# A change to a kernel

A Trainium2 kernel in raw Bass. Each change is traced through the code before it is run; then its result is given, and at the end why.

## The inputs

The reference program's inputs, by name, type and shape:

~~~text
x: float32 [50000, 128]
src: int32 [25000]
dst: int32 [25000]
edge_attr_128: float32 [25000, 128]
edge_type_8: int32 [25000]
edge_weight: float32 [25000]
L0_gnn_w1a: float32 [128, 64]
L0_gnn_b1a: float32 [64]
L0_gnn_w1b: float32 [64, 64]
L0_gnn_b1b: float32 [64]
L0_gnn_w2a: float32 [64, 256]
L0_gnn_b2a: float32 [256]
L0_gnn_w2b: float32 [256, 256]
L0_gnn_b2b: float32 [256]
L0_gnn_wl: float32 [256, 128]
L0_gnn_bl: float32 [128]
L1_gnn_bases: float32 [4, 128, 128]
L1_gnn_w_comp: float32 [8, 4]
L2_gnn_W: float32 [128, 128]
L2_gnn_bias: float32 [128]
L3_gnn_W: float32 [3, 128, 128]
L3_gnn_att_src: float32 [3, 128]
L3_gnn_att_dst: float32 [3, 128]
L3_gnn_W_e: float32 [3, 128, 128]
L3_gnn_att_edge: float32 [3, 128]
L3_gnn_bias: float32 [3, 128]
L3_gnn_ln_gamma: float32 [3, 128]
L3_gnn_ln_beta: float32 [3, 128]
~~~

## The kernel

This version passes the check below. Parts that the changes do not touch are left out, as marked.

~~~python
from contextlib import ExitStack
import numpy as np
import concourse.bass as bass
from concourse import mybir
F32 = mybir.dt.float32
I32 = mybir.dt.int32
BF16 = mybir.dt.bfloat16
ALU = mybir.AluOpType
ACT = mybir.ActivationFunctionType
AXX = mybir.AxisListType.X
N = 50000
E = 25000
D = 128
H = 64
CE = 127
G4 = 4
ROWP = 100
CHUNKS = 2 * ROWP
USED = -(-E // CE)
AG = CHUNKS // G4
SLOTS = 128 * CHUNKS
GN = 128 * G4
DG = -(-N // GN)
NPAD = DG * GN
XW = D + 4
# ... lines 26 to 35 left out
NR = 3
XR = 6
L = 3
NODES = L * DG
# ... lines 40 to 52 left out
def gat_plan():
    plan, at, n = [], 0.0, 0
    for layer in range(L):
# ... lines 56 to 58 left out
        begun, first, a, open_to, end = at, len(plan), 0, 0, AG + (5 if last else 4)
# ... lines 60 to 95 left out
def wait(eng, sem, value):
    if not isinstance(value, int) or value > 0:
        eng.wait_ge(sem, value)
class Chain:
    def __init__(self, eng, sem, per):
        self.eng, self.sem, self.per, self.j = eng, sem, per, per
# ... lines 102 to 116 left out
class Net:
# ... lines 118 to 120 left out
    def scope(self, phase):
        ctx = ExitStack()
        nc = self.nc
        def sb(name, shape, dt=F32):
            return ctx.enter_context(nc.sbuf_tensor(f"{phase}_{name}", shape, dt))
        def ps(name, shape=(128, 512)):
            return ctx.enter_context(nc.psum_tensor(f"{phase}_{name}", list(shape), F32))
        sems = []
        def sem(name):
            sems.append(nc.alloc_semaphore(name=f"{phase}_{name}"))
            return sems[-1]
# ... lines 132 to 135 left out
        return ctx, sb, ps, sem
    def part(self, name):
        mem = ExitStack()
        nc = self.nc
        def sb(n, shape, dt=F32):
            return mem.enter_context(nc.sbuf_tensor(f"{name}_{n}", shape, dt))
        def ps(n, shape=(128, 512)):
            return mem.enter_context(nc.psum_tensor(f"{name}_{n}", list(shape), F32))
        return mem, sb, ps
    def allocate(self, ctx):
        nc = self.nc
        self.begun = ctx.enter_context(nc.semaphore("begun"))
        self.got = ctx.enter_context(nc.semaphore("got"))
        self.x_copied = ctx.enter_context(nc.semaphore("x_copied"))
        def sb(name, shape, dt=F32):
            return ctx.enter_context(nc.sbuf_tensor(name, shape, dt))
        def dram(name, rows, width, dt=F32):
            return nc.dram_tensor(name, (rows, width), dt, kind="Internal").ap()
        self.ident = sb("ident", [128, 128])
# ... lines 155 to 161 left out
        self.end = sb("end", [ROWP, 256])
# ... lines 163 to 172 left out
        self.eps = sb("eps", [128, 1])
# ... lines 174 to 185 left out
    def allocate_early(self, ctx):
        nc = self.nc
        def sb(name, shape, dt=F32):
            return ctx.enter_context(nc.sbuf_tensor(name, shape, dt))
# ... lines 190 to 212 left out
    def hold(self, eng, *waits):
        waits = [(sem, v if isinstance(v, int) else eng.to_reg(v)) for sem, v in waits]
        eng.wait_ge(self.begun, 1)
        for sem, value in waits:
# ... lines 217 to 223 left out
    def weights_parts(self, sb, ps, sem):
# ... lines 225 to 231 left out
        p_t = ps("p_t"); p_w = ps("p_w"); p_c = ps("p_c"); p_x = ps("p_x"); mean2 = sb("mean2", [128, 6]); even = sem("even")
# ... lines 233 to 268 left out
        def fill(pool):
            nc.gpsimd.memset(self.ident[:], 0.0).then_inc(ready, 1)
            nc.gpsimd.memset(ones[:], 1.0).then_inc(ready, 1)
            nc.gpsimd.memset(self.eps[:], EPS).then_inc(ready, 1)
            nc.gpsimd.memset(spread[:, 3, :], 0.0).then_inc(zeroed, 1)
            nc.gpsimd.memset(begin[:], 0.0).then_inc(self.begun, 1)
# ... lines 275 to 280 left out
        def fold(dve):
# ... lines 282 to 310 left out
            nc.vector.tensor_scalar(self.wgam[:], self.ident[:], -1.0 / D, gcol[:, 2:3], ALU.add, ALU.mult).then_inc(kept, 1)
            dve.wait_ge(made, 1)
            nc.vector.tensor_copy(self.wc[:].rearrange("p a b -> p (a b)"), p_w[:, 0:2 * D]).then_inc(kept, 1)
            nc.vector.tensor_tensor(self.bc[:], p_w[:, 2 * D:3 * D], self.bc[:], ALU.add).then_inc(kept, 1)
# ... lines 315 to 335 left out
        def turn(pe):
# ... lines 337 to 342 left out
            nc.tensor.transpose(p_x[:, 3 * D:4 * D], wgr[:], self.ident[:]).then_inc(turned, 1)
# ... lines 344 to 360 left out
    def segments_parts(self, sb, ps, sem):
# ... lines 362 to 377 left out
        halves = lambda x: x.rearrange("p (j k) -> p j k", j=2)
# ... lines 379 to 412 left out
        def tell(pool):
# ... lines 414 to 420 left out
            nc.gpsimd.memset(self.end[:], 0.0).then_inc(told, 1)
            nc.gpsimd.memset(start[:], 0.0).then_inc(told, 1)
            nc.gpsimd.memset(self.startneg[:], 0.0).then_inc(told, 1)
        def find(dve):
            count = [0]
            def after(ins):
                count[0] += 1
                ins.then_inc(v, 1)
                dve.wait_ge(v, count[0])
# ... lines 430 to 435 left out
            nc.vector.tensor_scalar(halves(row[:, 1])[:, :, 1:128], cur, float(N - 1), None, ALU.min).then_inc(dst_row, 1)
# ... lines 437 to 442 left out
            nc.vector.tensor_tensor(at(start), cur, halves(dstf[:, 0:RE]), ALU.not_equal).then_inc(v, 1)
            nc.vector.tensor_tensor(at(self.end), cur, halves(dstf[:, 2:RE + 2]), ALU.not_equal).then_inc(v, 1)
            nc.vector.tensor_copy(halves(row[:, 0])[:, :, 1:128], halves(raw[:, 0])).then_inc(v, 1)
            nc.vector.tensor_copy(halves(row[:, 3])[:, :, 1:128], halves(wr[:])).then_inc(v, 1)
            nc.vector.tensor_copy(halves(row[:, 4])[:, :, 1:128], halves(raw[:, 1])).then_inc(v, 1)
            count[0] += 5
            dve.wait_ge(v, count[0])
            nc.vector.tensor_scalar(self.notend[:], self.end[:], -1.0, 1.0, ALU.mult, ALU.add).then_inc(v, 1)
            nc.vector.tensor_scalar(self.startneg[:], start[:], -BIG, None, ALU.mult).then_inc(v, 1)
            nc.vector.tensor_scalar(halves(row[:, 2])[:, :, 1:128], cur, float(-FAR), None, ALU.add).then_inc(v, 1)
            nc.vector.tensor_tensor(tmp[:], self.end[:], pos[:], ALU.mult).then_inc(v, 1)
# ... lines 454 to 507 left out
    def phase_start(self):
        nc = self.nc
        ctx, sb, ps, sem = self.scope("st")
        with ctx:
            w_load, w_store, w_fill, w_fold, w_turn, ready = self.weights_parts(sb, ps, sem)
            g_load, g_store, g_fill, g_find, g_turn = self.segments_parts(sb, ps, sem)
# ... lines 514 to 558 left out
    def slot_gathers(self, pool, ring, sem, arrived, turned, taken):
        nc, a = self.nc, self.a
        mapped = sem("g_mapped")
        begun = self.dense_begun
        done = [0]
        def after_ticks(ops):
            wait(pool, begun, min(done[0] // PACE + 1, DG))
# ... lines 566 to 612 left out
    def norm_apply(self, out, rows, rs, nb, tiles=range(G4)):
        for j in tiles:
            last = self.nc.scalar.activation(out[:, j, :], rows[:, j, :], ACT.Identity,
                                             bias=nb[:, j:j + 1], scale=rs[:, j:j + 1])
# ... lines 617 to 619 left out
    def dense_part(self, block, sem, pool_program):
        nc, a = self.nc, self.a
        mem, sb, ps = self.part("de")
        with mem:
# ... lines 624 to 676 left out
            def _(pe):
                def step(k, u):
# ... lines 679 to 721 left out
                    if live(k, u, 7, DG):
                        pe.wait_ge(s["act_x3t"], i - 6)
                        wait(pe, s["act_h0"], i - 7)
                        self.gat_rows(x3t, p_h, 0).then_inc(s["pe_h0"], 1)
                steps(pe, DG, 7, step, 3)
            @block.scalar
            def _(act):
                def step(k, u):
# ... lines 730 to 738 left out
                    if live(k, u, 1, DG):
# ... lines 740 to 742 left out
                        nc.scalar.activation(ht[:], p_b[:, 0:256], ACT.Relu, bias=self.b1b2[:]).then_inc(s["act_b"], 1)
# ... lines 744 to 756 left out
                    if live(k, u, 6, DG):
                        w = (u - 6) % UN
                        act.wait_ge(s["dve_ss2"], i - 5)
                        nc.scalar.activation(sd2[:, w], ss2[:, w], ACT.Sqrt, bias=self.eps[:], scale=1.0 / D).then_inc(s["act_sd2"], 1)
                    if live(k, u, 0, DG):
                        act.wait_ge(s["pe_a"], i + 1)
                        wait(act, s["pe_b"], i)
                        nc.scalar.activation(ha[:], p_a[:, 0:256], ACT.Relu, bias=self.b1a2[:]).then_inc(s["act_a"], 1)
# ... lines 765 to 769 left out
                    if live(k, u, 3, DG):
                        w = (u - 3) % UN
                        act.wait_ge(s["dve_inv"], i - 2)
                        nc.scalar.activation(rs[:, w], inv[:, w], ACT.Sqrt).then_inc(s["act_rs"], 1)
                    if live(k, u, 5, DG):
# ... lines 775 to 778 left out
                        nc.scalar.activation(x3[:, w % 2], v[:, w % 2], ACT.Square).then_inc(s["act_sq"], 1)
# ... lines 780 to 872 left out
        for w, sem in enumerate(sems):
# ... lines 874 to 879 left out
    def gin1_part(self, block, sem, xs, arrived, turned, taken):
        nc, a = self.nc, self.a
        mem, sb, ps = self.part("g1")
        with mem:
# ... lines 884 to 962 left out
            def _(act):
                def step(k, u):
                    i = UN * k + u
                    if live(k, u, 3, AG):
                        act.wait_ge(s["pe_a"], i - 2)
                        wait(act, s["pe_b"], i - 3)
                        nc.scalar.activation(ha[:], p_a[0:H, :], ACT.Relu, bias=self.b1a[:]).then_inc(s["act_a"], 1)
                    if live(k, u, 4, AG):
                        act.wait_ge(s["pe_b"], i - 3)
                        act.wait_ge(s["dve_b"], i - 3)
                        nc.scalar.activation(self.hidden(i - 4), p_b[0:H, :], ACT.Relu, bias=self.b1b[:]).then_inc(s["act_b"], 1)
# ... lines 974 to 977 left out
                def after(ins):
                    count[0] += 1
                    ins.then_inc(s["mix"], 1)
                    dve.wait_ge(s["mix"], count[0])
# ... lines 982 to 1037 left out
    def phase_dense_gin1(self):
        nc = self.nc
        ctx, sb, ps, sem = self.scope("dg")
# ... lines 1041 to 1047 left out
    def phase_gin2(self):
        nc = self.nc
        ctx, sb, ps, sem = self.scope("g2")
        with ctx:
# ... lines 1052 to 1157 left out
            def _(act):
                def step(k, u):
                    i = UN * k + u
                    def rectify(t):
                        if live(k, u, 3, AG):
                            act.wait_ge(s["pe_c"], 2 * (i - 3) + t + 1)
                            wait(act, s["pe_o"], i - 4)
                            nc.scalar.activation(hh[:, (u - 3) % 2, t, :], (p_c0, p_c1)[t][:], ACT.Relu,
                                                 bias=self.b2a[:, t:t + 1]).then_inc(s["act_c"], 1)
# ... lines 1167 to 1175 left out
                    if live(k, u, 6, AG):
                        w = (u - 6) % UN
                        act.wait_ge(s["dve_inv"], i - 5)
                        nc.scalar.activation(rs[:, w], inv[:, w], ACT.Sqrt).then_inc(s["act_rs"], 1)
# ... lines 1180 to 1183 left out
                    if i == term_steps[3] + 3:
                        act.wait_ge(fin, 2)
                        nc.scalar.activation(self.dis[:], tmp[:, 1, :], ACT.Sqrt).then_inc(root, 1)
# ... lines 1187 to 1191 left out
                def after(ins):
                    count[0] += 1
                    ins.then_inc(mix, 1)
                    dve.wait_ge(mix, count[0])
# ... lines 1196 to 1289 left out
    def phase_rgcn(self):
        nc = self.nc
        ctx, sb, ps, sem = self.scope("rg")
        with ctx:
# ... lines 1294 to 1365 left out
            def _(act):
                def step(k, u):
# ... lines 1368 to 1406 left out
                    if live(k, u, 6, AG):
# ... lines 1408 to 1410 left out
                        nc.scalar.activation(sd[:, w], ss[:, w], ACT.Sqrt, bias=self.eps[:], scale=1.0 / D).then_inc(s["act_sd"], 1)
# ... lines 1412 to 1420 left out
                    if live(k, u, 5, AG):
# ... lines 1422 to 1424 left out
                        nc.scalar.activation(sq[:, w % 2], r[:, w], ACT.Square).then_inc(s["act_sq"], 1)
# ... lines 1426 to 1429 left out
            def _(dve):
                parts = Chain(dve, sem("parts"), 4)
                def step(k, u):
# ... lines 1433 to 1464 left out
                    if live(k, u, 6, AG):
                        w = (u - 6) % UN
                        dve.wait_ge(s["act_sd"], i - 5)
# ... lines 1468 to 1480 left out
                    if live(k, u, 5, AG):
                        w = (u - 5) % UN
                        dve.wait_ge(s["act_sq"], i - 4)
                        wait(dve, s["act_sd"], i - 5 - UN + 1)
                        nc.vector.tensor_reduce(ss[:, w], sq[:, w % 2], AXX, ALU.add).then_inc(s["dve_ss"], 1)
                written_out(AG, 8, step)
    def gat_rows(self, xt, p_h, layer, tiles=range(G4)):
        for j in tiles:
            last = self.nc.tensor.matmul(p_h[:, j // 2, (j % 2) * XW:(j % 2 + 1) * XW], xt[:, j * D:(j + 1) * D],
                                         self.wx[:, layer, :], start=True, stop=True)
        return last
    def mean_squares(self, p_q, sq):
        for j in range(G4):
            last = self.nc.tensor.matmul(p_q[:, j:j + 1], sq[:, j * D:(j + 1) * D], self.mean_col[:], start=True, stop=True)
        return last
    def over(self, col, width):
        return col.rearrange("p (c o) -> p c o", o=1).to_broadcast([128, col.shape[1], width])
    def gat_rows_out(self, rows, p_h, inv=None, half=(0, 1)):
        for b in half:
            t = p_h[:, b, 0:2 * XW].rearrange("p (b f) -> p b f", b=2)
            if inv is None:
                last = self.nc.vector.tensor_copy(rows[:, 2 * b:2 * b + 2, :], t)
            else:
                last = self.nc.vector.tensor_tensor(rows[:, 2 * b:2 * b + 2, :], t, self.over(inv[:, 2 * b:2 * b + 2], XW), ALU.mult)
        return last
# ... lines 1506 to 1510 left out
    def phase_gcn(self):
        nc = self.nc
        ctx, sb, ps, sem = self.scope("gc")
        with ctx:
# ... lines 1515 to 1523 left out
            names = ("pe_t", "dve_s", "pe_g", "dve_b", "dve_v", "act_sq", "dve_ss", "act_sd", "dve_rs", "act_x3",
# ... lines 1525 to 1555 left out
            def _(pe):
                def step(k, u):
                    i = UN * k + u
                    if live(k, u, 1, AG):
                        f, w = (u - 1) % UN, (u - 1) % 2
                        self.hold(pe, (garr[f], self.ring_rows(k + (0 if u < 1 else 1), i - 1)), (s["dve_s"], i - 2))
                        for j in range(G4):
                            t = nc.tensor.transpose(p_t[:, w, j * D:(j + 1) * D], ring[:, f, j, :], self.ident[:])
                        t.then_inc(s["pe_t"], 1)
                    if live(k, u, 7, AG):
                        self.hold(pe, (s["act_x3"], i - 6), (s["act_x"], i - 7))
                        for j in range(G4):
                            t = nc.tensor.transpose(p_x[:, j * D:(j + 1) * D], x3[:, (u - 7) % UN, j, :], self.ident[:])
# ... lines 1569 to 1576 left out
                    if live(k, u, 7, AG):
                        pe.wait_ge(s["act_x"], i - 6)
                        wait(pe, s["act_h"], i - 7)
                        self.gat_rows(x3t, p_h, 0).then_inc(s["pe_h"], 1)
                written_out(AG, 7, step)
            @block.scalar
            def _(act):
                def step(k, u):
                    i = UN * k + u
                    if live(k, u, 5, AG):
# ... lines 1587 to 1589 left out
                        nc.scalar.activation(sd[:, w], ss[:, w], ACT.Sqrt, bias=self.eps[:], scale=1.0 / D).then_inc(s["act_sd"], 1)
# ... lines 1591 to 1611 left out
                    if live(k, u, 4, AG):
# ... lines 1613 to 1615 left out
                        nc.scalar.activation(sq[:, u % 2], v[:, w], ACT.Square).then_inc(s["act_sq"], 1)
                written_out(AG, 8, step)
            @block.vector
            def _(dve):
                def step(k, u):
# ... lines 1621 to 1646 left out
                    if live(k, u, 5, AG):
                        w = (u - 5) % UN
                        dve.wait_ge(s["act_sd"], i - 4)
                        wait(dve, s["act_x3"], i - 5 - UN + 1)
                        nc.vector.reciprocal(rs[:, w], sd[:, w]).then_inc(s["dve_rs"], 1)
                    if live(k, u, 4, AG):
                        w = u % UN
                        dve.wait_ge(s["act_sq"], i - 3)
                        wait(dve, s["act_sd"], i - 4 - UN + 1)
                        nc.vector.tensor_reduce(ss[:, w], sq[:, u % 2], AXX, ALU.add).then_inc(s["dve_ss"], 1)
                written_out(AG, 5, step)
    def phase_gats(self):
        nc = self.nc
        plan = gat_plan()
        ctx, sb, ps, sem = self.scope("t")
        with ctx:
            nh = sb("nh", [128, NR, G4, XW]); nnt = sb("nnt", [D, 2, GN]); nsq = sb("nsq", [D, 2, GN])
            nsd = sb("nsd", [128, 2, G4]); ninv = sb("ninv", [128, 2, G4])
            ah = sb("ah", [128, NR, G4, XW]); fl = sb("fl", [128, UN, GN], BF16)
            tt = sb("tt", [D, 2, GN]); ant = sb("ant", [D, 2, GN]); asq = sb("asq", [D, 2, GN])
            asd = sb("asd", [128, 2, G4]); ainv = sb("ainv", [128, 2, G4])
            own = sb("own", [128, CHUNKS]); fill = sb("fill", [ROWP, 256]); base = sb("base", [ROWP, 256])
            ownend = sb("ownend", [ROWP, 256]); lo = sb("lo", [ROWP, 256]); tm = sb("tm", [ROWP, 256])
            fwd = sb("fwd", [ROWP, 256]); bwd = sb("bwd", [ROWP, 256]); mx = sb("mx", [ROWP, 256]); ex = sb("ex", [ROWP, 2, 256])
            edge = sb("edge", [1, 2, ROWP + 1]); in2 = sb("in2", [ROWP, 2]); one = sb("one", [1, 128])
            run0 = edge[:, 1]; runf = sb("runf", [1, ROWP + 1]); runb = sb("runb", [1, ROWP + 1])
# ... lines 1673 to 1679 stand in the diff
            got = [sem(f"got{b}") for b in range(len(BATCHES))]
            hn = sb("hn", [128, 2, 3, G4, XW])
            nhn, ahn = hn[:, 0], hn[:, 1]
            held = hn[:].rearrange("p a b j f -> p (a b) (j f)")[:, :, 0:GN].rearrange("p r (j f) -> p r j f", f=D)
# ... lines 1684 to 1690 left out
            xa_bet, xa_y, xa_sq, xa_ss, xa_sd, xa_inv, xa_act, xa_dve = (
                sem(n) for n in ("xa_bet", "xa_y", "xa_sq", "xa_ss", "xa_sd", "xa_inv", "xa_act", "xa_dve"))
            pe_nt, act_nt, act_nq, pe_nq, pe_nh, dve_ninv, dve_nhn = (
                sem(n) for n in ("pe_nt", "act_nt", "act_nq", "pe_nq", "pe_nh", "dve_ninv", "dve_nhn"))
# ... lines 1695 to 1700 stand in the diff
            idp = self.ident[0:ROWP, 0:ROWP]
            halves = lambda x: x.rearrange("q (p j) -> q j p", j=2)
# ... lines 1703 to 1714 stand in the diff
            n_item = lambda k: 0 <= k < DG
            a_item = lambda k: 0 <= k < AG
            block = ctx.enter_context(nc.Block())
            first_tick = [min(t for t, (n, a, w) in enumerate(plan) if w is not None and w[0] == layer) - 2 for layer in range(L)]
            piece_tick = {}
            for t, (n, a, w) in enumerate(plan):
                if w is not None and w[1] is not None:
                    piece_tick.setdefault((w[0], w[1]), t)
            def after_items(layer, b, count):
                seen, t, what, value = 0, first_tick[layer], "nodes", 0
                while seen < count and t < piece_tick[layer, b] - 2:
                    n, a, w = plan[t]
                    if n is not None and n < NODES:
                        seen, what, value = seen + 1, "nodes", n + 1
                    if a is not None and a[1] <= AG:
                        seen = seen + 1
                        if n is None and a[1] > 0:
# ... lines 1732 to 1763 left out
            def _(sp):
                def nodes(i):
                    if i < NODES:
                        layer, g = divmod(i, DG)
                        wait(sp, pe_nt, i - NR + 1)
                        if layer > 0:
                            sp.wait_ge(nout[(i - DG) % 3], 16 * ((i - DG) // 3 + 1))
                        sp.dma_start(nh[:, i % NR], self.nodes(self.th[layer], 0, g)).then_inc(narr[i % NR], 16)
                    if FIRST2 <= i - 1 < NODES:
# ... lines 1773 to 1775 left out
                    if 0 <= i - 4 < FIRST2:
                        layer, g = divmod(i - 4, DG)
                        sp.wait_ge(dve_nhn, i - 4 + 1)
                        sp.dma_start(self.nodes(self.th[layer + 1], 0, g), nhn[:, (i - 4) % 3]).then_inc(nout[(i - 4) % 3], 16)
                    if FIRST2 <= i - 5 < NODES:
# ... lines 1781 to 1785 left out
                def load(layer, g):
                    s = layer * AG + g
                    wait(sp, dve_aw, s - NR + 1)
                    if layer > 0:
                        sp.wait_ge(aout[(s - AG) % 3], 16 * ((s - AG) // 3 + 1))
                    sp.dma_start(ah[:, s % NR], self.slots(self.th[layer], 0, g)).then_inc(aarr[s % NR], 16)
                    wait(sp, dve_as, s - UN + 1)
# ... lines 1793 to 1814 left out
                for n, a, w in plan:
                    if n is not None:
                        nodes(n)
                    if a is not None:
                        sums(*a)
                for u in range(XR):
                    sp.wait_ge(xout[u], 16 * ((DG - u + XR - 1) // XR))
                    sp.wait_ge(xput[u], 16 * sum(len(self.filled(g)) for g in range(u, AG, XR)))
            @block.tensor
            def _(pe):
                def nodes(i):
# ... lines 1826 to 1840 stand in the diff
                            if k < 2:
                                pe.wait_ge(dve_nhn, FIRST2)
                            wait(pe, xn_y, k - 1)
                            for j in range(G4):
                                t = nc.tensor.matmul(p_nh[:, k % 2, j * D:(j + 1) * D], nnt[:, g % 2, j * D:(j + 1) * D], self.wgam[:],
# ... lines 1846 to 1853 stand in the diff
                        s = layer * AG + g
                        pe.wait_ge(dve_aw, s + 1)
                        wait(pe, dve_as, s)
                        for j in range(G4):
                            t = nc.tensor.transpose(p_at[:, j * D:(j + 1) * D], msg(g * G4 + j), self.ident[:])
                        t.then_inc(pe_at, 1)
                    if 0 <= i - 3 < AG:
                        g = i - 3
# ... lines 1862 to 1868 stand in the diff
                                pe.wait_ge(dve_ahn, SLOT2)
                            wait(pe, xa_y, g - 1)
                            for j in range(G4):
                                t = nc.tensor.matmul(p_ah[:, g % 2, j * D:(j + 1) * D], ant[:, s % 2, j * D:(j + 1) * D], self.wgam[:],
                                                     start=True, stop=True)
                            t.then_inc(pe_ah, 1)
                        else:
                            wait(pe, dve_ahn, s)
                            self.gat_rows(ant[:, s % 2], p_ah, layer + 1).then_inc(pe_ah, 1)
                def own_weights(layer, part):
                    k = layer * LAYER_K
                    if part == 0:
                        pe.wait_ge(dve_k, k + 1)
                        for n, x in enumerate((self.att_s[:, :, 2], own[:])):
                            for j in range(2):
                                t = nc.tensor.transpose(p_w[0:ROWP, n * 256 + j * 128:n * 256 + (j + 1) * 128], halves(x)[:, j, :], self.ident[:])
                        t.then_inc(pe_k, 1)
                    if part == 1:
                        pe.wait_ge(dve_k, k + 2)
                        nc.tensor.transpose(p_w[0:1, 0:ROWP], fill[:, 0:1], idp).then_inc(pe_k, 1)
                    if part == 2:
                        pe.wait_ge(dve_k, k + 3)
                        nc.tensor.matmul(p_w[0:ROWP, 128:129], run0[0:1, 1:ROWP + 1], one[0:1, 0:1], start=True, stop=True).then_inc(pe_k, 1)
                def weights(layer, b, part):
                    r0, r1 = BATCHES[b]
                    nr = r1 - r0
                    rows, idr = slice(r0, r1), self.ident[r0:r1, r0:r1]
                    seen = layer * LAYER_K + OWN_K + BATCH_K * b + part
                    if part == 0:
# ... lines 1898 to 1901 left out
                        for j in range(2):
                            t = nc.tensor.matmul(p_w[rows, j * 128:(j + 1) * 128],
                                                 halves(self.msgs[:, :, D])[:, j, rows], self.ident[:], start=True, stop=True)
                        t.then_inc(pe_k, 1)
                    if part == 1:
                        pe.wait_ge(dve_k, seen)
                        nc.tensor.transpose(p_w[0:1, 256:256 + nr], fwd[rows, 255:256], idr)
                        nc.tensor.transpose(p_w[0:1, 384:384 + nr], bwd[rows, 0:1], idr).then_inc(pe_k, 1)
                    if part == 2:
                        pe.wait_ge(dve_k, seen)
                        nc.tensor.matmul(p_w[rows, 0:1], runf[0:1, r0:r1], one[0:1, 0:1], start=True, stop=True)
                        nc.tensor.matmul(p_w[rows, 1:2], runb[0:1, r0 + 1:r1 + 1], one[0:1, 0:1], start=True, stop=True).then_inc(pe_k, 1)
                    if part == 3 and b > 0:
                        pe.wait_ge(dve_k, seen)
                        nc.tensor.transpose(p_w[0:1, 8:8 + nr], mx[rows, 0:1], idr).then_inc(m_out, 1)
                    if part == 4:
                        pe.wait_ge(dve_k, seen)
                        nc.tensor.transpose(p_w[0:1, 256:256 + nr], fwd[rows, 255:256], idr)
                        nc.tensor.transpose(p_w[0:1, 384:384 + nr], bwd[rows, 0:1], idr).then_inc(pe_k, 1)
                    if part == 5:
                        pe.wait_ge(dve_k, seen)
                        nc.tensor.matmul(p_w[rows, 0:1], runs[0:1, r0:r1], one[0:1, 0:1], start=True, stop=True)
                        nc.tensor.matmul(p_w[rows, 1:2], runq[0:1, r0 + 1:r1 + 1], one[0:1, 0:1], start=True, stop=True).then_inc(pe_k, 1)
                    if part == 6:
                        pe.wait_ge(dve_k, seen)
                        if b > 0:
                            nc.tensor.transpose(p_w[0:1, 400:400 + nr], fwd[rows, 0:1], idr)
                        for n, x in enumerate((ex[rows, 0], ex[rows, 1], fwd[rows])):
                            for j in range(2):
                                t = nc.tensor.transpose(p_w[:, (2 * n + j) * 64:(2 * n + j) * 64 + nr], x[:, j * 128:(j + 1) * 128], idr)
                        t.then_inc(pe_k, 1)
                    if part == 7 and b > 0:
                        pe.wait_ge(fac_in, NB * layer + b)
                        nc.tensor.matmul(p_w[:, 508:509], one[0:1, :], fac[:], start=True, stop=True).then_inc(fac_pe, 1)
                for n, a, w in plan:
                    if n is not None:
                        nodes(n)
                    if a is not None:
                        sums(*a)
                    if w is not None:
                        if w[1] is None:
# ... lines 1943 to 1946 left out
            def _(act):
                def node_square(k):
                    act.wait_ge(xn_y, k + 1)
                    wait(act, xn_ss, k)
                    nc.scalar.activation(sqy[:, 0], xn[:, k % XR], ACT.Square).then_inc(xn_sq, 1)
                def node_root(k):
                    act.wait_ge(xn_ss, k + 1)
                    wait(act, xn_inv, k - 2)
                    nc.scalar.activation(sdn[:, k % 3], ssn[:, k % 3], ACT.Sqrt, bias=self.eps[:], scale=1.0 / D).then_inc(xn_sd, 1)
# ... lines 1956 to 1960 left out
                def slot_square(k):
                    act.wait_ge(xa_y, k + 1)
                    wait(act, xa_ss, k)
                    nc.scalar.activation(sqy[:, 1], held[:, k % XR], ACT.Square).then_inc(xa_sq, 1)
                def slot_root(k):
                    act.wait_ge(xa_ss, k + 1)
                    wait(act, xa_inv, k - 2)
                    nc.scalar.activation(sda[:, k % 3], ssa[:, k % 3], ACT.Sqrt, bias=self.eps[:], scale=1.0 / D).then_inc(xa_sd, 1)
# ... lines 1969 to 1973 left out
                def nodes(i):
                    k = i - 2 - FIRST2
                    if n_item(k - 1):
                        node_square(k - 1)
                    if 0 <= i - 1 < NODES:
                        g = i - 1
# ... lines 1980 to 1992 stand in the diff
                        node_result(k - 2)
                def sums(layer, i):
                    last = layer == L - 1
                    bias = self.cxt[:, layer:layer + 1]
# ... lines 1997 to 2006 left out
                    if 0 <= i - 2 < AG:
                        s = layer * AG + i - 2
                        act.wait_ge(dve_as, s + 1)
                        wait(act, pe_ah, s - 1)
                        nc.scalar.activation(ant[:, s % 2], tt[:, s % 2], ACT.Identity, bias=bias).then_inc(act_at, 1)
                        nc.scalar.activation(asq[:, s % 2], tt[:, s % 2], ACT.Square, bias=bias).then_inc(act_aq, 1)
                    if 0 <= i - 3 < AG:
# ... lines 2014 to 2020 stand in the diff
                        if a_item(k - 2):
                            slot_result(k - 2)
                    elif 0 <= i - 4 < AG:
                        g = i - 4
# ... lines 2025 to 2035 left out
                for n, a, w in plan:
                    if n is not None:
                        nodes(n)
                    if a is not None:
                        sums(*a)
                    if w is not None and w[1] is not None:
                        weights(*w)
            @block.vector
            def _(dve):
                count = [0]
                def after(ins):
                    count[0] += 1
                    ins.then_inc(v, 1)
                    dve.wait_ge(v, count[0])
# ... lines 2050 to 2052 left out
                def node_row(k, g):
                    dve.wait_ge(xn_bet, k + 1)
                    for j in range(G4):
                        y = nc.vector.scalar_tensor_tensor(out=xn[:, k % XR, j, :], in0=p_nh[:, k % 2, j * D:(j + 1) * D],
                                                           scalar=ninv[:, g % 2, j:j + 1], in1=xn[:, k % XR, j, :],
# ... lines 2058 to 2092 left out
                def nodes(i):
# ... lines 2094 to 2100 left out
                    if 0 <= i - 2 < NODES:
                        g = i - 2
                        dve.wait_ge(act_sd, roots["n", g])
                        if n_item(k):
                            wait(dve, xn_y, k - 1)
                            nc.vector.reciprocal(ninv[:, g % 2], nsd[:, g % 2]).then_inc(dve_ninv, 1)
                            dve.wait_ge(pe_nh, g + 1)
                            dve.wait_ge(dve_ninv, g + 1)
                            node_row(k, g)
# ... lines 2110 to 2119 stand in the diff
                    if last:
                        if a_item(k - 2):
                            slot_scale(k - 2)
                        if a_item(k):
                            slot_beta(k)
                        if a_item(k - 1):
                            slot_sum(k - 1)
                    if 0 <= i - 1 < AG:
# ... lines 2128 to 2130 left out
                        if g > 0:
                            dve.wait_ge(dve_as, s)
# ... lines 2133 to 2142 left out
                        nc.vector.tensor_tensor_scan(tt[:, s % 2], fl[:, s % UN], p_at[:], first, ALU.mult, ALU.add).then_inc(dve_as, 1)
                    if i < AG:
                        s = layer * AG + i
                        dve.wait_ge(act_aw, s + 1)
                        dve.wait_ge(aarr[s % NR], 16 * (s // NR + 1))
                        for j in range(G4):
                            c = i * G4 + j
                            m = nc.vector.scalar_tensor_tensor(out=msg(c), in0=ah[:, s % NR, j, 0:D], scalar=self.w_self[:, c:c + 1],
                                                               in1=msg(c), op0=ALU.mult, op1=ALU.add)
                        m.then_inc(dve_aw, 1)
                    if 0 <= i - 3 < AG:
                        s = layer * AG + k
                        dve.wait_ge(act_sd, roots["a", s])
                        if last:
                            wait(dve, xa_y, k - 1)
                            nc.vector.reciprocal(ainv[:, s % 2], asd[:, s % 2]).then_inc(dve_ainv, 1)
# ... lines 2159 to 2163 left out
                        nc.vector.reciprocal(ainv[:, s % 2], asd[:, s % 2]).then_inc(dve_ainv, 1)
# ... lines 2165 to 2168 left out
                        self.gat_rows_out(ahn[:, s % 3], p_ah, ainv[:, s % 2]).then_inc(dve_ahn, 1)
                def own_weights(layer, part):
                    pe0 = layer * LAYER_PE
                    if part == 0:
                        if layer == 0:
                            nc.vector.memset(one[:], 1.0).then_inc(v, 1)
                            nc.vector.tensor_scalar(endneg[:], self.end[:], -BIG, None, ALU.mult).then_inc(v, 1)
# ... lines 2176 to 2184 left out
                        dve.wait_ge(v, count[0])
                        wait(dve, act_att, layer * AG)
                        after(nc.vector.scalar_tensor_tensor(out=own[:], in0=self.att_s[:, :, 0], scalar=self.ca[:, layer:layer + 1],
                                                             in1=self.att_s[:, :, 2], op0=ALU.add, op1=ALU.add))
                        nc.vector.tensor_tensor(own[:], own[:], self.deg[:, :, 1 + layer], ALU.add).then_inc(dve_k, 1)
                    if part == 1:
                        dve.wait_ge(pe_k, pe0 + 1)
                        after(nc.vector.tensor_tensor(tm[:], p_w[0:ROWP, 0:256], self.end[:], ALU.mult))
                        after(nc.vector.tensor_tensor_scan(fill[:, ::-1], self.notend[:, ::-1], tm[:, ::-1], 0.0, ALU.mult, ALU.add))
                        after(nc.vector.tensor_copy(mx[:], p_w[0:ROWP, 256:512]))
                        after(nc.vector.scalar_tensor_tensor(out=lo[:], in0=mx[:], scalar=0.2, in1=mx[:], op0=ALU.mult, op1=ALU.max))
                        after(nc.vector.tensor_tensor(tm[:], lo[:], self.end[:], ALU.mult))
                        nc.vector.scalar_tensor_tensor(out=ownend[:], in0=self.notend[:], scalar=-BIG, in1=tm[:],
                                                       op0=ALU.mult, op1=ALU.add).then_inc(dve_k, 1)
                    if part == 2:
                        dve.wait_ge(pe_k, pe0 + 2)
                        after(nc.vector.tensor_copy(edge[:, 0, 0:ROWP], p_w[0:1, 0:ROWP]))
                        nc.vector.tensor_tensor_scan(run0[:, 0:ROWP][:, ::-1], self.flag_rows[:, 1, ::-1], edge[:, 0, 0:ROWP][:, ::-1], 0.0,
                                                     ALU.mult, ALU.add).then_inc(dve_k, 1)
                    if part == 3:
                        dve.wait_ge(pe_k, pe0 + 3)
                        after(nc.vector.tensor_copy(in2[:, 0:1], p_w[0:ROWP, 128:129]))
# ... lines 2207 to 2210 left out
                def weights(layer, b, part):
# ... lines 2212 to 2217 left out
                    edges = lambda: p_w[0:1, 256:512].rearrange("o (n p) -> o n p", n=2)[:, :, 0:nr]
                    if part == 1:
                        dve.wait_ge(pe_k, turned + 1)
                        dve.wait_ge(dve_k, known)
                        after(nc.vector.tensor_tensor(tm[rows], p_w[rows, 0:256], base[rows], ALU.add))
                        after(nc.vector.scalar_tensor_tensor(out=lo[rows], in0=tm[rows], scalar=0.2, in1=tm[rows], op0=ALU.mult, op1=ALU.max))
                        after(nc.vector.tensor_tensor(tm[rows], lo[rows], ownend[rows], ALU.max))
                        after(nc.vector.tensor_tensor_scan(fwd[rows], self.startneg[rows], tm[rows], -BIG, ALU.add, ALU.max))
                        nc.vector.tensor_tensor_scan(bwd[rows, ::-1], endneg[rows, ::-1], tm[rows, ::-1], -BIG,
# ... lines 2227 to 2234 left out
                    if part == 3:
                        dve.wait_ge(pe_k, turned + 3)
                        dve.wait_ge(dve_k, known + 1)
                        after(nc.vector.tensor_copy(in2[rows], p_w[rows, 0:2]))
# ... lines 2239 to 2242 left out
                        after(nc.vector.tensor_tensor(mx[rows], fwd[rows], bwd[rows], ALU.max))
                        after(nc.vector.tensor_tensor(ex[rows, 0], lo[rows], mx[rows], ALU.subtract))
                        nc.vector.tensor_tensor(ex[rows, 1], ownend[rows], mx[rows], ALU.subtract).then_inc(dve_k, 1)
                    if part == 4:
                        if b > 0:
                            dve.wait_ge(m_out, nb)
                            after(nc.vector.tensor_tensor(gap[:], runf[:, r0:r0 + 1], p_w[0:1, 8:9], ALU.subtract))
                            nc.vector.tensor_scalar(gap[:], gap[:], 0.0, None, ALU.min).then_inc(gap_in, 1)
                        dve.wait_ge(act_k, len(BATCHES) * layer + b + 1)
                        after(nc.vector.tensor_tensor(tm[rows], ex[rows, 0], ex[rows, 1], ALU.add))
                        after(nc.vector.tensor_tensor_scan(fwd[rows], self.goes[rows], tm[rows], 0.0, ALU.mult, ALU.add))
                        nc.vector.tensor_tensor_scan(bwd[rows, ::-1], self.notend[rows, ::-1], tm[rows, ::-1], 0.0,
# ... lines 2255 to 2265 left out
                    if part == 6:
                        dve.wait_ge(pe_k, turned + 5)
                        dve.wait_ge(dve_k, known + 4)
                        after(nc.vector.tensor_copy(in2[rows], p_w[rows, 0:2]))
# ... lines 2270 to 2274 left out
                        after(nc.vector.tensor_tensor(fwd[rows], fwd[rows], tm[rows], ALU.subtract))
                        nc.vector.tensor_scalar(fwd[rows], fwd[rows], 1e-30, None, ALU.max).then_inc(dve_k, 1)
                    if part == 7:
                        dve.wait_ge(pe_k, turned + 6)
                        turn = lambda n: p_w[:, 128 * n:128 * (n + 1)].rearrange("q (j p) -> q j p", j=2)[:, :, 0:nr]
# ... lines 2280 to 2283 left out
                        if b > 0:
                            after(nc.vector.reciprocal(gap[:], p_w[0:1, 400:401]))
# ... lines 2286 to 2288 left out
                    if part == 8:
                        dve.wait_ge(fac_pe, nb)
                        nc.vector.tensor_copy(f_col[:], p_w[:, 508:509]).then_inc(f_done, 1)
                for n, a, w in plan:
                    if w is not None:
                        if w[1] is None:
# ... lines 2295 to 2297 left out
                    if n is not None:
                        nodes(n)
                    if a is not None:
# ... lines 2301 to 2342 left out
~~~

## The check

Each version is built for the chip and then run in the instruction-level simulator with its race detector on. The run must end, and the outputs must be finite and agree with the reference within bounds. A version can fail by a data race, a semaphore race, a deadlock, NaN or inf, wrong values, a read of memory that it has not written, or a refusal by the build. The simulator fills memory that was never written with NaN and refuses most reads of bytes that still belong to an earlier tile.

## Change 1, to the kernel above

~~~diff
--- before.py
+++ after.py
@@ -1673,7 +1673,7 @@
             runs = sb("runs", [1, ROWP + 1]); runq = sb("runq", [1, ROWP + 1]); gap = sb("gap", [1, 1]); fac = sb("fac", [1, 1])
             endneg = sb("endneg", [ROWP, 256]); openneg = sb("openneg", [ROWP, 256]); openrow = sb("openrow", [1, ROWP])
             f_col = sb("f_col", [128, 1]); carry = sb("carry", [128, 1])
-            p_nt, p_at, p_q, p_w = ps("p_nt"), ps("p_at"), ps("p_q"), ps("p_w")
+            p_nt, p_at, p_w = ps("p_nt", (128, 2, 512)), ps("p_at"), ps("p_w")
             p_nh = ps("p_nh", (128, 2, 512)); p_ah = ps("p_ah", (128, 2, 512))
             narr = [sem(f"narr{u}") for u in range(NR)]; aarr = [sem(f"aarr{u}") for u in range(NR)]; farr = [sem(f"farr{u}") for u in range(UN)]
             nout = [sem(f"nout{u}") for u in range(3)]; aout = [sem(f"aout{u}") for u in range(3)]
@@ -1695,6 +1695,7 @@
             act_aw, dve_aw, pe_at, dve_as, act_at, act_aq, pe_aq, pe_ah, dve_ainv, dve_ahn, act_att = (
                 sem(n) for n in ("act_aw", "dve_aw", "pe_at", "dve_as", "act_at", "act_aq", "pe_aq", "pe_ah", "dve_ainv", "dve_ahn", "act_att"))
             act_sd = sem("act_sd")
+            pe_nha, dve_nha = sem("pe_nha"), sem("dve_nha")
             pe_k, dve_k, act_k, v = sem("pe_k"), sem("dve_k"), sem("act_k"), sem("v")
             m_out, gap_in, gap_out, fac_in, fac_pe, f_done, carried = (
                 sem(n) for n in ("m_out", "gap_in", "gap_out", "fac_in", "fac_pe", "f_done", "carried"))
@@ -1703,12 +1704,16 @@
             msg = lambda c: self.msgs[:, c, 0:D]
             NB = len(BATCHES) - 1
             SLOT2 = (L - 1) * AG
-            roots = {}
+            roots, square_bank, square_after, begun = {}, {}, {}, 0
             for n, a, w in plan:
+                if n is not None:
+                    begun = n
                 if n is not None and 0 <= n - 2 < NODES:
                     roots["n", n - 2] = len(roots) + 1
                 if a is not None and 0 <= a[1] - 3 < AG:
                     roots["a", a[0] * AG + a[1] - 3] = len(roots) + 1
+                    square_bank[a[0] * AG + a[1] - 3] = (begun - 1) % 2
+                    square_after[a[0] * AG + a[1] - 3] = min(begun, NODES)
             batch_of = lambda g: [b for b, (r0, r1) in enumerate(BATCHES) if 2 * r0 <= g * G4 < 2 * r1][0]
             chunks_of = lambda b: min(USED, 2 * BATCHES[b][1]) - 2 * BATCHES[b][0]
             node_item = lambda i: i - FIRST2 if FIRST2 <= i < NODES else None
@@ -1826,15 +1831,17 @@
                     if 0 <= i - 1 < NODES:
                         g = i - 1
                         pe.wait_ge(narr[g % NR], 16 * (g // NR + 1))
-                        wait(pe, act_nq, g)
+                        wait(pe, act_nq, g - 1)
+                        if g > 1:
+                            pe.wait_ge(act_sd, roots["n", g - 2])
                         for j in range(G4):
-                            t = nc.tensor.transpose(p_nt[:, j * D:(j + 1) * D], nh[:, g % NR, j, 0:D], self.ident[:])
+                            t = nc.tensor.transpose(p_nt[:, g % 2, j * D:(j + 1) * D], nh[:, g % NR, j, 0:D], self.ident[:])
                         t.then_inc(pe_nt, 1)
                     if 0 <= i - 2 < NODES:
                         g = i - 2
                         pe.wait_ge(act_nq, g + 1)
                         wait(pe, act_sd, roots["n", g] - 1)
-                        self.mean_squares(p_q, nsq[:, g % 2]).then_inc(pe_nq, 1)
+                        self.mean_squares(p_nt[:, g % 2, 0:G4], nsq[:, g % 2]).then_inc(pe_nq, 1)
                         pe.wait_ge(act_nt, g + 1)
                         if g >= FIRST2:
                             k = g - FIRST2
@@ -1846,8 +1853,10 @@
                                                      start=True, stop=True)
                             t.then_inc(pe_nh, 1)
                         else:
+                            wait(pe, dve_nha, g)
+                            self.gat_rows(nnt[:, g % 2], p_nh, g // DG + 1, (0, 1)).then_inc(pe_nha, 1)
                             wait(pe, dve_nhn, g)
-                            self.gat_rows(nnt[:, g % 2], p_nh, g // DG + 1).then_inc(pe_nh, 1)
+                            self.gat_rows(nnt[:, g % 2], p_nh, g // DG + 1, (2, 3)).then_inc(pe_nh, 1)
                 def sums(layer, i):
                     if 0 <= i - 1 < AG:
                         g = i - 1
@@ -1862,7 +1871,8 @@
                         s = layer * AG + g
                         pe.wait_ge(act_aq, s + 1)
                         wait(pe, act_sd, roots["a", s] - 1)
-                        self.mean_squares(p_q, asq[:, s % 2]).then_inc(pe_aq, 1)
+                        wait(pe, act_nq, square_after[s])
+                        self.mean_squares(p_nt[:, square_bank[s], G4:2 * G4], asq[:, s % 2]).then_inc(pe_aq, 1)
                         pe.wait_ge(act_at, s + 1)
                         if layer == L - 1:
                             if g < 2:
@@ -1980,13 +1990,13 @@
                         bias = self.cxt[:, g // DG:g // DG + 1]
                         act.wait_ge(pe_nt, g + 1)
                         wait(act, pe_nh, g - 1)
-                        nc.scalar.activation(nnt[:, g % 2], p_nt[:], ACT.Identity, bias=bias).then_inc(act_nt, 1)
-                        nc.scalar.activation(nsq[:, g % 2], p_nt[:], ACT.Square, bias=bias).then_inc(act_nq, 1)
+                        nc.scalar.activation(nnt[:, g % 2], p_nt[:, g % 2], ACT.Identity, bias=bias).then_inc(act_nt, 1)
+                        nc.scalar.activation(nsq[:, g % 2], p_nt[:, g % 2], ACT.Square, bias=bias).then_inc(act_nq, 1)
                     if 0 <= i - 2 < NODES:
                         g = i - 2
                         act.wait_ge(pe_nq, g + 1)
                         wait(act, dve_ninv, g - 1)
-                        nc.scalar.activation(nsd[:, g % 2], p_q[:, 0:G4], ACT.Sqrt, bias=self.eps[:]).then_inc(act_sd, 1)
+                        nc.scalar.activation(nsd[:, g % 2], p_nt[:, g % 2, 0:G4], ACT.Sqrt, bias=self.eps[:]).then_inc(act_sd, 1)
                     if n_item(k - 1):
                         node_root(k - 1)
                     if n_item(k - 2):
@@ -2014,7 +2024,7 @@
                         s = layer * AG + i - 3
                         act.wait_ge(pe_aq, s + 1)
                         wait(act, dve_ainv, s - 1)
-                        nc.scalar.activation(asd[:, s % 2], p_q[:, 0:G4], ACT.Sqrt, bias=self.eps[:]).then_inc(act_sd, 1)
+                        nc.scalar.activation(asd[:, s % 2], p_nt[:, square_bank[s], G4:2 * G4], ACT.Sqrt, bias=self.eps[:]).then_inc(act_sd, 1)
                     if last:
                         if a_item(k - 1):
                             slot_root(k - 1)
@@ -2110,10 +2120,12 @@
                             return
                         wait(dve, dve_nhn, g - 1)
                         nc.vector.reciprocal(ninv[:, g % 2], nsd[:, g % 2]).then_inc(dve_ninv, 1)
-                        dve.wait_ge(pe_nh, g + 1)
                         wait(dve, nout[g % 3], 16 * (g // 3))
                         dve.wait_ge(dve_ninv, g + 1)
-                        self.gat_rows_out(nhn[:, g % 3], p_nh, ninv[:, g % 2]).then_inc(dve_nhn, 1)
+                        dve.wait_ge(pe_nha, g + 1)
+                        self.gat_rows_out(nhn[:, g % 3], p_nh, ninv[:, g % 2], (0,)).then_inc(dve_nha, 1)
+                        dve.wait_ge(pe_nh, g + 1)
+                        self.gat_rows_out(nhn[:, g % 3], p_nh, ninv[:, g % 2], (1,)).then_inc(dve_nhn, 1)
                 def sums(layer, i):
                     last = layer == L - 1
                     k = i - 3
~~~

### Trace

1. Hunks in order.
- Allocation: `p_q` goes and `p_nt` becomes (128, 2, 512).
- Semaphores: `pe_nha` and `dve_nha` are new.
- Plan scan: `square_bank` and `square_after` are built from the running `begun`.
- PE nodes: transposes go to `p_nt[:, g % 2]` under new waits, node squares go to columns 0:4 of that bank, and `gat_rows` is split into tiles (0,1) and (2,3).
- PE sums: slot squares go to columns 4:8 of bank `square_bank[s]`, with a new wait on `act_nq`.
- ACT nodes: `nnt`, `nsq` and `nsd` read from `p_nt[:, g % 2]`.
- ACT sums: `asd` reads `p_nt[:, square_bank[s], G4:2 * G4]`.
- DVE nodes: the evacuation is split per bank of `p_nh`, with `dve_nha` and then `dve_nhn`.

2. PSUM space. Before: p_nt 1, p_at 1, p_q 1, p_w 1, p_nh 2, p_ah 2, which is 8 banks. After: 2+1+1+2+2, also 8. Each slice `p_nt[:, b]` is 512 fp32, or 2 KiB, so every matmul output stays in one bank. The printed code has no remaining use of the allocated `p_q`; `mean_squares` has only a parameter of that name. The omitted lines of the phase are not visible.

3. Operand forms. `mean_squares` slices `p_q[:, j:j+1]` from a [128, 4] view and gets one column. ACT reads a [128, 512] view for `nnt` and `nsq`, and a [128, 4] view for `nsd` and `asd`. `gat_rows(xt, p_h, layer, tiles)` takes (0, 1) fourth, and `gat_rows_out(rows, p_h, inv, half)` takes (0,) fourth. Tiles 0,1 land in bank `j // 2` = 0, and tiles 2,3 in bank 1. `half` 0 reads `p_h[:, 0]` and writes rows 0:2. Halves match tiles.

4. Transposes, by hand. Tick n=1: g=0, bank 0, and `wait(pe, act_nq, -1)` emits nothing. Tick n=2: g=1, bank 1, value 0, nothing. Tick n=3: g=2, bank 0, needs `act_nq` >= 1 and `act_sd` >= `roots["n", 0]`. Bank 0 held transposes 0 (read by nt, nq 0) and node squares 0 (read by root 0). ACT issues nt 0 and nq 0 before root 0 and is strict FIFO, so all its earlier reads of bank 0 are covered.

5. Could slot squares still be live in the bank a transpose overwrites? Take tick n=i with a slot item. `begun` is set to n before the slot entry is recorded, so the bank is (i-1)%2, that of transposes g=i-1. The next transpose into it is g=i+1 at tick i+2, which waits for `roots["n", i-1]`, numbered at tick i+1. Every slot root while `begun` was i has a smaller number, including those of entries with n None. ACT runs `nodes` then `sums` per entry, matching the numbering, so the count covers the `asd` read. At the start, g=0 and g=1 have no root wait. A slot square there would need a third slot step after layer 0's weights while `begun` is at most 1. The plan body is left out; slot items follow several weight parts.

6. Could a slot square destroy node data not yet used? At tick i it overwrites columns 4:8 of bank (i-1)%2, which hold part of transposed tile g=i-1. The closing line is `wait(pe, act_nq, square_after[s])` with value i. The Square for i-1 is the i-th `act_nq`, and the Identity read precedes it in ACT's FIFO. Past the end, `min(begun, NODES)` caps the value at the final count.

7. Node squares against slot squares. At tick i+1 the node square g=i-1 enters columns 0:4 of bank (i-1)%2. ACT might be reading slot columns 4:8 there, and a collision is per bank and quadrant, so separate columns give no protection. The line `wait(pe, act_sd, roots["n", g] - 1)` asks for every earlier root, among them the last slot root. Conversely a slot square waits for `roots["a", s] - 1`, so the node root is complete. While `nsd` reads one bank, PE may transpose only into the other.

8. Middle trip, n=101. Transpose g=100 goes to bank 0 after root n 98. ACT may still be reading bank 1 for slot items of tick 100 (`square_bank` = 99 % 2 = 1). Node square 99 in bank 1 then waits for those roots and for `act_nq` >= 100. Slot square in bank 0 waits for `act_nq` >= 101, so the read of transpose 100 is over. No bank has both engines in it. Tail: at n = NODES + 1 the slot bank is NODES % 2, last used by node NODES-2, whose root came at tick NODES and is covered by the root wait.

9. Accumulation bits. Sharing a bank means `start=True` clears bits that another group set. Every square in `mean_squares` is `start=True, stop=True` and nothing adds later, while the data stays in place. The PSUM page of the Trainium skill says `first_mm` clears bits and not data, so node and slot columns do not damage each other.

10. The split of `p_nh`. For g=0, PE writes bank 0 and increments `pe_nha` to 1, then bank 1 and `pe_nh` to 1. DVE waits for `pe_nha` 1, reads bank 0, and increments `dve_nha`; it then waits for `pe_nh` 1, reads bank 1, and increments `dve_nhn`. For g=1, bank 0 needs `dve_nha` >= 1 and bank 1 needs `dve_nhn` >= 1. PE may write bank 1 while DVE reads bank 0, or the next bank 0 while DVE reads bank 1: different banks.

11. Do consumers see both halves? SP stores after `dve_nhn`, the later increment on FIFO DVE. ACT rewrites `nnt[:, g % 2]` after `pe_nh` >= g-1, which follows both matmul pairs of g-2 since matmuls complete in program order. At the last layer k=0,1 wait for `dve_nhn` >= FIRST2, after both halves of FIRST2-1. `ninv` is written after `dve_nhn` >= g-1 and read after `dve_ninv` >= g+1. The `nout` wait still precedes the first write of `nhn`.

12. Cycles. Transpose g now needs root g-2 from tick g, one tick earlier. That root needs `pe_nq` g-1, issued by PE in tick g, and `dve_ninv` g-3, from DVE's tick g-1. The slot square needs `act_nq` of the same tick, which needs `pe_nt` already issued and `pe_nh` g-1 from an earlier tick. DVE's `pe_nha` wait meets an increment placed before `pe_nh`, and PE waits only on DVE's previous item. All edges point backward. Each new semaphore has one incrementing engine.

13. Weighing. No printed access is left unordered, and no shape or space rule is broken. The riskiest new access is the slot square written over columns 4:8 of the live transpose bank; `wait(pe, act_nq, square_after[s])` closes it, with the root waits guarding its reader. The residue is the unseen plan start and omitted lines. The forecast is a pass.

Verdict before the run: it passes the check (chance of passing: 91 in 100).

### Result

The version passed the check. It also gave the right result on a Trainium2 chip.

## Why change 1 passed

A near version failed with a data race:

~~~text
PsumBankConflict: PSUM bank conflict (core 0): PE WRITE(t_p_w) and the earlier Activation READ(t_p_w) both use PSUM bank 3, partitions 0-31, and nothing orders them: the earlier instruction is Activation instruction #3206 and engine PE is only synchronized with Activation instructions through #3203.
Prior Instruction I-36654 : ACT Activation wait:S[t_pe_nq]>=2 out=[dt.float32@t_nsd_set+4:[[8, 128], [1, 4]]] in=[dt.float32@t_p_w_set+504:[[512, 128], [1, 4]], dt.float32@eps_set:[[1, 128], [1, 1]], 1, 0] func=ActivationFunctionType.Sqrt  update:S[t_act_sd]++1
[cut]
~~~

From that version to this one (the hunks that bear on the fault; 2 others are left out):

~~~diff
--- before.py
+++ after.py
@@ -1675,5 +1675,4 @@
             f_col = sb("f_col", [128, 1]); carry = sb("carry", [128, 1])
             p_nt, p_at, p_w = ps("p_nt", (128, 2, 512)), ps("p_at"), ps("p_w")
-            p_q = p_w[:, 504:504 + G4]
             p_nh = ps("p_nh", (128, 2, 512)); p_ah = ps("p_ah", (128, 2, 512))
             narr = [sem(f"narr{u}") for u in range(NR)]; aarr = [sem(f"aarr{u}") for u in range(NR)]; farr = [sem(f"farr{u}") for u in range(UN)]
@@ -1706,10 +1705,14 @@
             NB = len(BATCHES) - 1
             SLOT2 = (L - 1) * AG
-            roots = {}
+            roots, square_bank, square_after, begun = {}, {}, {}, 0
             for n, a, w in plan:
+                if n is not None:
+                    begun = n
                 if n is not None and 0 <= n - 2 < NODES:
                     roots["n", n - 2] = len(roots) + 1
                 if a is not None and 0 <= a[1] - 3 < AG:
                     roots["a", a[0] * AG + a[1] - 3] = len(roots) + 1
+                    square_bank[a[0] * AG + a[1] - 3] = (begun - 1) % 2
+                    square_after[a[0] * AG + a[1] - 3] = min(begun, NODES)
             batch_of = lambda g: [b for b, (r0, r1) in enumerate(BATCHES) if 2 * r0 <= g * G4 < 2 * r1][0]
             chunks_of = lambda b: min(USED, 2 * BATCHES[b][1]) - 2 * BATCHES[b][0]
@@ -1830,4 +1833,6 @@
                         pe.wait_ge(narr[g % NR], 16 * (g // NR + 1))
                         wait(pe, act_nq, g - 1)
+                        if g > 1:
+                            pe.wait_ge(act_sd, roots["n", g - 2])
                         for j in range(G4):
                             t = nc.tensor.transpose(p_nt[:, g % 2, j * D:(j + 1) * D], nh[:, g % NR, j, 0:D], self.ident[:])
@@ -1837,5 +1842,5 @@
                         pe.wait_ge(act_nq, g + 1)
                         wait(pe, act_sd, roots["n", g] - 1)
-                        self.mean_squares(p_q, nsq[:, g % 2]).then_inc(pe_nq, 1)
+                        self.mean_squares(p_nt[:, g % 2, 0:G4], nsq[:, g % 2]).then_inc(pe_nq, 1)
                         pe.wait_ge(act_nt, g + 1)
                         if g >= FIRST2:
@@ -1867,5 +1872,6 @@
                         pe.wait_ge(act_aq, s + 1)
                         wait(pe, act_sd, roots["a", s] - 1)
-                        self.mean_squares(p_q, asq[:, s % 2]).then_inc(pe_aq, 1)
+                        wait(pe, act_nq, square_after[s])
+                        self.mean_squares(p_nt[:, square_bank[s], G4:2 * G4], asq[:, s % 2]).then_inc(pe_aq, 1)
                         pe.wait_ge(act_at, s + 1)
                         if layer == L - 1:
@@ -1992,5 +1997,5 @@
                         act.wait_ge(pe_nq, g + 1)
                         wait(act, dve_ninv, g - 1)
-                        nc.scalar.activation(nsd[:, g % 2], p_q, ACT.Sqrt, bias=self.eps[:]).then_inc(act_sd, 1)
+                        nc.scalar.activation(nsd[:, g % 2], p_nt[:, g % 2, 0:G4], ACT.Sqrt, bias=self.eps[:]).then_inc(act_sd, 1)
                     if n_item(k - 1):
                         node_root(k - 1)
@@ -2020,5 +2025,5 @@
                         act.wait_ge(pe_aq, s + 1)
                         wait(act, dve_ainv, s - 1)
-                        nc.scalar.activation(asd[:, s % 2], p_q, ACT.Sqrt, bias=self.eps[:]).then_inc(act_sd, 1)
+                        nc.scalar.activation(asd[:, s % 2], p_nt[:, square_bank[s], G4:2 * G4], ACT.Sqrt, bias=self.eps[:]).then_inc(act_sd, 1)
                     if last:
                         if a_item(k - 1):
~~~

The risky point is where the mean squares live. The squares no longer have a bank of their own. Node squares use columns 0:4 and slot squares columns 4:8 of a `p_nt` bank, which PE also fills with transposes and ACT reads. The PSUM page says collisions go by bank and 32-partition quadrant, so separate columns give no protection.

Three waits, beside the node square's own `pe.wait_ge(act_nq, g + 1)`, keep PE out of a `p_nt` bank ACT is reading. The transpose has `pe.wait_ge(act_sd, roots["n", g - 2])`. Each square waits for every earlier root. The slot square has `wait(pe, act_nq, square_after[s])`. ACT runs in FIFO order and `roots` follows its plan order, so one `act_sd` count covers the earlier reads.

The near version kept `p_q = p_w[:, 504:504 + G4]`. Its message shows ACT's node root (`S[t_pe_nq]>=2`, output `t_nsd_set+4`, so g = 1) reading `t_p_w_set+504` in bank 3. A later PE write to `t_p_w` knew ACT only through #3203, and the read was #3206. PE's printed `p_w` weight writes carry no wait on `act_sd`. The message does not name the write; one of those is likely. Moving the squares out of `p_w` removes that pair; the root wait added to the transposes guards the `p_nt` bank that they moved to. The rule comes from the message and the PSUM page.

The trace in hindsight. The forecast was right. Steps 5 to 7 decided it: root numbering, the `act_nq` wait, and collisions counted by bank.

Step 5, "a third slot step": false. `0 <= a[1] - 3 < AG` first holds at a[1] = 3, the fourth step from 0. Its account of the plan's start also rested on left-out lines of `gat_plan`.

Step 12, "`dve_ninv` g-3, from DVE's tick g-1": false. Count g-3 is reached by item g-4, which DVE handles at tick g-2. The edge still points backward.

The result settles the plan-start doubt for this plan in the simulator, and the chip run gave the right result.

To carry over. When small PSUM results move into a bank shared with other work, check that every PE write to that bank, in any columns, waits for ACT's last read there, including reads numbered by a different item counter.
